# A change to a kernel

A Trainium2 kernel in raw Bass. Each change is traced through the code before it is run; then its result is given, and at the end why.

## The inputs

From the reference program:

~~~python
kernel_name = 'mk_xattn_ffn_d2_seqx_r4_84fd2f'
~~~

The reference program's inputs, by name, type and shape:

~~~text
x: float32 [8, 256, 256]
ctx_1024: float32 [8, 256, 256]
L0_xattn_ifgate_w: float32 [16, 768]
L0_xattn_ifgate_b: float32 [16]
L0_xattn_outnorm_w: float32 [256]
L0_ffn_w1: float32 [1024, 256]
L0_ffn_b1: float32 [1024]
L0_ffn_w2: float32 [256, 1024]
L0_ffn_b2: float32 [256]
L1_ffn_Wg: float32 [256, 8]
L1_ffn_bg: float32 [8]
L1_ffn_W1: float32 [8, 256, 1024]
L1_ffn_b1: float32 [8, 1024]
L1_ffn_W2: float32 [8, 1024, 256]
L1_ffn_b2: float32 [8, 256]
~~~

## The kernel

This version passes the check below. Parts that the changes do not touch are left out, as marked.

~~~python
import math
import numpy as np
import concourse.bass as bass
from concourse import mybir
from contextlib import ExitStack
F32, BF16, I32, U8 = mybir.dt.float32, mybir.dt.bfloat16, mybir.dt.int32, mybir.dt.uint8
ALU = mybir.AluOpType
ACT = mybir.ActivationFunctionType
AX = mybir.AxisListType
P = 128
B, S, D = 8, 256, 256
T = B * S
NT = T // P
TB = S // P
NC = D // P
NH, DH = 8, 32
NBH = B * NH
VH = DH + 1
# ... lines 19 to 21 left out
E, FE = 8, 1024
NF = FE // P
BLK = 128
BT = BLK // P
NBLK = (2 * T + E * (BLK - 1)) // BLK
# ... lines 27 to 32 left out
NG = T // GT
SW = S + P
HG = 4
VG = HG * VH
SPLIT_PIECES = 4
NQT = 4
# ... lines 39 to 45 stand in the diff
        self.eng, self.sem, self.base, self.n, self.entry = eng, sem, 0, 0, 0
    def __call__(self, ins):
        self.n += 1
        ins.then_inc(self.sem, 1)
        self.eng.wait_ge(self.sem, self.base + self.n)
    def enter(self):
        self.entry = self.base + self.n
    def loop(self, it, steps):
        self.base, self.n = self.entry + it * steps, 0
    def passed(self, steps):
        assert self.n == steps, (self.n, steps)
    def leave(self, its, steps):
        self.base, self.n = self.entry + its * steps, 0
class Space:
    def __init__(self, *pools):
        self.pools = [[p, 0, p.shape[1]] for p in pools]
    def cut(self, *shape, dt=F32, pool=None):
        n = int(np.prod(shape[1:]))
        words = (n + 1) // 2 if dt == BF16 else n
        for k, entry in enumerate(self.pools):
            view, at, size = entry
            if at + words <= size and pool in (None, k):
                entry[1] += words
                v = view[0:shape[0], at:at + words]
                break
        else:
            raise AssertionError(("no room", shape, [(a, s) for _, a, s in self.pools]))
        if dt != F32:
            v = v.bitcast(dt)
        if len(shape) > 2:
            names = "abcd"[:len(shape) - 1]
            v = v.rearrange(f"p ({' '.join(names)}) -> p {' '.join(names)}",
                            **{names[k]: shape[k + 1] for k in range(len(names) - 1)})
        return v
def row(view, i):
# ... lines 81 to 94 left out
def program(nc, A, out):
    cx = ExitStack()
    with cx:
        def sb(name, shape, dt=F32):
            return cx.enter_context(nc.sbuf_tensor(name, shape, dt))
        x_all = sb("x_all", [P, NT, D])
        vaug_t = sb("vaug", [P, NT * VA])
        region_t = sb("region", [P, NT * D])
# ... lines 103 to 122 left out
        vaug = vaug_t[:, :].rearrange("p (k n) -> p k n", k=NT)
        w2v = w2pair[:, :].rearrange("p (e f a n) -> p e f a n", e=E, f=NF, a=2)
        w2hi, w2lo = w2v[:, :, :, 0], w2v[:, :, :, 1]
# ... lines 126 to 137 stand in the diff
        def layer_stats(dve, chain, var_ready):
            for i in range(NT):
                last = dve.bn_stats(stats[:, i, :], x_all[:, i, :])
# ... lines 141 to 147 left out
        def split_piece(pool, n, k, casts):
# ... lines 149 to 158 left out
            pool.tensor_tensor(lo, src, hi, ALU.subtract).then_inc(w_split, 1)
# ... lines 160 to 163 left out
        def low_piece(pool, n, k, highs):
# ... lines 165 to 167 left out
            pool.tensor_tensor(w2lo[:, n - E, fs], wstage[:, piece(k)].rearrange("p (f n) -> p f n", n=D), w2hi[:, n - E, fs],
                               ALU.subtract).then_inc(w_split, 1)
        def load_piece(sp, n, k):
            if n:
                sp.wait_ge(w_split, (n - 1) * SPLIT_PIECES + k + 1)
            sp.dma_start(wstage[:, piece(k)], A["wall"][n, :, piece(k)]).then_inc(w_in[k], 16)
        space = Space(scratch, aux)
# ... lines 175 to 188 left out
        with ExitStack() as c:
            sem = lambda n: c.enter_context(nc.semaphore("g_" + n))
            x_in = [sem(f"x_in{q}") for q in range(NQT)]
            ctx_in, small_in = sem("ctx_in"), sem("small_in")
            kt_in = [sem("kt_in0"), sem("kt_in1")]
            made, ch, chp, cha = sem("made"), sem("dve_chain"), sem("pool_chain"), sem("act_chain")
# ... lines 195 to 213 left out
            with nc.Block() as block:
                @block.sync
                def _(sp):
                    xv = A["x"].rearrange("(k p) d -> p k d", p=P)
                    for q in range(NQT):
                        sp.dma_start(x_all[:, QT * q:QT * q + QT, :], xv[:, QT * q:QT * q + QT, :]).then_inc(x_in[q], 16)
                    for q in range(NQT):
                        sp.wait_ge(x_in[q], 16)
                    for k in range(NT):
                        sp.dma_start(vaug[:, k, :].rearrange("p (h c) -> p h c", h=NH)[:, :, 0:DH],
                                     A["ctx"][k * P:(k + 1) * P, :].rearrange("p (h c) -> p h c", h=NH)).then_inc(ctx_in, 16)
                    for k in range(SPLIT_PIECES):
                        load_piece(sp, 0, k)
                    sp.wait_ge(ctx_in, 16 * NT)
                @block.gpsimd
                def _(pool):
# ... lines 230 to 238 left out
                    chain(pool.affine_select(out=ident[:, :], in_=ident[:, :], compare_op=ALU.not_equal, fill=1.0, base=0,
                                             pattern=[[-1, P]], channel_multiplier=1))
# ... lines 241 to 247 left out
                    for hb in range(2):
                        for j in range(3):
                            v = sel[h, hb, j].rearrange("p (l r) -> p l r", l=4)[:, :, NH * j:NH * j + NH]
                            pool.affine_select(out=v, in_=v, compare_op=ALU.not_equal, fill=1.0, base=-32 * hb,
                                               pattern=[[-NH, 4], [-1, NH]], channel_multiplier=1)
# ... lines 253 to 256 left out
                    pool.affine_select(out=negm, in_=negm, compare_op=ALU.is_ge, fill=MASKED, base=0,
                                       pattern=[[0, HG], [1, P]], channel_multiplier=-1)
                    for l in range(4):
                        for j in range(3):
                            chain(pool.affine_select(out=pick, in_=pick, compare_op=ALU.not_equal, fill=1.0, base=-(32 * l + NH * j),
                                                     pattern=[[-1, NH]], channel_multiplier=1))
                    pool.tensor_copy(heads, pick.unsqueeze(2).broadcast_to([P, NH, P]))
                    chain(pool.memset(blk, 1.0))
                    chain(pool.affine_select(out=blk, in_=blk, compare_op=ALU.is_ge, fill=0.0, base=0,
                                             pattern=[[-DH, HG], [0, VH]], channel_multiplier=1))
                    pool.affine_select(out=blk, in_=blk, compare_op=ALU.is_ge, fill=0.0, base=DH - 1,
                                       pattern=[[DH, HG], [0, VH]], channel_multiplier=-1)
# ... lines 269 to 271 left out
                def _(pe):
# ... lines 273 to 318 left out
                def _(dve):
# ... lines 320 to 337 left out
                    for q in range(NQT):
                        dve.wait_ge(x_in[q], 16)
# ... lines 340 to 357 left out
                    dve.tensor_tensor(mr[h], L[h], M[h], ALU.subtract).then_inc(m_ready, 1)
# ... lines 359 to 362 left out
                    dve.tensor_tensor(mparts[h, 2], nM[h], mparts[h, 1], ALU.subtract).then_inc(mp_ready, 1)
# ... lines 364 to 369 left out
                def _(act):
                    chain = Chain(act, cha)
                    act.dma_start(wif, A["ifwT"].rearrange("(c p) n -> p c n", p=P)).then_inc(small_in, 16)
                    act.dma_start(ifb, A["ifb"]).then_inc(small_in, 16)
                    act.dma_start(gain, A["outnorm"].partition_broadcast(P)).then_inc(small_in, 16)
                    ctv = A["ctxT"].rearrange("(c p) t -> p c t", p=P)
                    for half in range(2):
                        n = slice(half * T // 2, (half + 1) * T // 2)
                        act.dma_start(kT[:, :, n], ctv[:, :, n]).then_inc(kt_in[half], 16)
                    for q in range(NQT):
                        n = slice(q * QT * P, (q + 1) * QT * P)
                        act.wait_ge(tp_ready, q + 1)
                        act.activation(qT[:, 0, n], tpp[:, q % 2, 0, :], ACT.Copy)
                        act.activation(qT[:, 1, n], tpp[:, q % 2, 1, :], ACT.Copy).then_inc(qt_ready, 1)
                    act.wait_ge(zb_ready, 1)
                    act.wait_ge(pre_ready, 1)
                    chain(act.activation(th, gp[:, 0:S], ACT.Tanh, bias=ifb, scale=1.0 / CAP))
                    act.preload_act_table_set("natural_log_exp_and_others")
                    chain(act.activation(ex[h], th[NBH:2 * NBH], ACT.Exp, scale=-CAP))
                    act.activation(soft[h], ex[h], ACT.Ln, bias=1.0).then_inc(lg_ready, 1)
                    act.wait_ge(m_ready, 1)
                    act.activation(tab[h, 0:S], mr[h], ACT.Exp)
                    act.activation(br[NBH:2 * NBH, 0:1], M[h, P - 1:P], ACT.Copy)
                    chain(act.activation(ex[h, 0:1], M[h, P - 1:P], ACT.Copy, scale=-1.0))
                    act.activation(tab[h, S:S + P], bb[h, 0:P], ACT.Exp, bias=ex[h, 0:1])
                    act.activation(tab[h, S + P:2 * S], M[h, P:S], ACT.Exp, bias=M[h, P - 1:P], scale=-1.0).then_inc(tab_ready, 1)
                    act.wait_ge(selm_ready, 1)
                    chain(act.activation(PM, selp[:, :, :], ACT.Copy))
        space = Space(aux, region)
# ... lines 399 to 406 left out
        with ExitStack() as c:
            sem = lambda n: c.enter_context(nc.semaphore("m_" + n))
            kp_ready, st_ready, st_read, o_ready, o_read = sem("kp_ready"), sem("st_ready"), sem("st_read"), sem("o_ready"), sem("o_read")
            arg_ready, exp_done, s_ready, mul_done = sem("arg_ready"), sem("exp_done"), sem("s_ready"), sem("mul_done")
            pv_done, pv0_read, pv1_read, sq_done, y_ready, y_used, ch, chp = (sem("pv_done"), sem("pv0_read"), sem("pv1_read"), sem("sq_done"),
                                                                      sem("y_ready"), sem("y_used"), sem("dve_chain"), sem("pool_chain"))
            ms_ready, ln_ready, rs_ready = sem("ms_ready"), sem("ln_ready"), sem("rs_ready")
            raw_in, bias_in, weight_steps, tot_ready, rw_ready = sem("raw_in"), sem("bias_in"), sem("weight_steps"), sem("tot_ready"), sem("rw_ready")
# ... lines 415 to 421 left out
            pvp = c.enter_context(nc.psum_tensor("pvp", [P, TB, 512], F32))
# ... lines 423 to 443 left out
            yp, unread = pvp[:, 0, 0:D], pvp[:, 1, :]
# ... lines 445 to 457 left out
            NU = 4
# ... lines 459 to 461 left out
            BANK = (1, 0, 1, 1)
            with nc.Block() as block:
                @block.sync
                def _(sp):
                    for b in range(B):
                        for k in range(SPLIT_PIECES):
                            load_piece(sp, b + 1, k)
                        for q in ((0,), (1, 2, 3))[b] if b < 2 else ():
                            src = A[("w1T", "w2T")[q // 2]]
                            if q < 2:
                                sp.dma_start(raw[q], src[q * P:(q + 1) * P, :]).then_inc(raw_in, 16)
                            else:
                                sp.dma_start(raw[q].rearrange("p (c f) -> p c f", c=NF0 // 2),
                                             src[(q - 2) * F0 // 2:(q - 1) * F0 // 2, :].rearrange("(c p) f -> p c f", p=P)).then_inc(raw_in, 16)
                        if b == 2:
                            sp.dma_start(b1bc, A["b1"].partition_broadcast(P)).then_inc(bias_in, 16)
                        if b == 3:
                            sp.dma_start(b2bc, A["b2"].partition_broadcast(P)).then_inc(bias_in, 16)
                    for n in range(E + 1, 2 * E):
                        for k in range(SPLIT_PIECES):
                            load_piece(sp, n, k)
                @block.tensor
                def _(pe):
# ... lines 485 to 499 left out
                    def decay(n):
                        b, i, g = n // NU, n % NU // 2, n % 2
                        at, rows, hb = BANK[n % NU], slice(32 * (b % 4), 32 * (b % 4) + 32), b // 4
# ... lines 503 to 534 left out
                    def totals():
                        pe.wait_ge(weight_steps, 4)
                        pe.wait_ge(pv1_read, TOT_AT // NU)
                        pe.matmul(pvp[:, 1, VA:VA + 4], ones_f[:, :], asum, start=True, stop=True).then_inc(tot_ready, 1)
# ... lines 539 to 609 left out
                def _(act):
# ... lines 611 to 620 left out
                    def roots(b):
# ... lines 622 to 624 left out
                        act.activation(rs, ln_, ACT.Exp, scale=-0.5).then_inc(rs_ready, 1)
# ... lines 626 to 629 left out
                    def rounded_quarter(q):
                        src, _ = quarter(q)
# ... lines 632 to 637 left out
                    def centred(i):
# ... lines 639 to 641 left out
                        act.activation(xc[:, i % NXC], x_all[:, i], ACT.Identity, bias=nmean[:, i:i + 1]).then_inc(xc_ready, 1)
# ... lines 643 to 662 left out
                    for n in range(UN):
# ... lines 664 to 667 left out
                        for k in range(HG):
                            at = b * NH + HG * g + k
# ... lines 670 to 703 left out
                def _(pool):
# ... lines 705 to 761 left out
                def _(dve):
# ... lines 763 to 809 left out
                    def weight_means():
                        dve.wait_ge(tot_ready, 1)
                        chain(dve.tensor_reduce(mw, pvp[:, 1, VA:VA + 4].rearrange("p (w h) -> p w h", w=2), AX.X, ALU.add))
                        chain(dve.tensor_scalar(mw, mw, 1.0 / (D * F0), 1e-5, ALU.mult, ALU.max))
                        dve.reciprocal(rw, mw).then_inc(rw_ready, 1)
                    def row_stats(b):
                        tiles = slice(TB * b, TB * b + TB)
# ... lines 817 to 824 left out
                        dve.tensor_scalar(vv[:, tiles], mv[:, tiles, 1], 1.0 + 1e-5, 1e-10, ALU.mult, ALU.add).then_inc(vv_ready, 1)
# ... lines 826 to 829 left out
                    def first_scale(i):
# ... lines 831 to 837 left out
                        dve.reciprocal(col(k1, i), col(top1, i)).then_inc(k1_ready, 1)
                        chain(dve.tensor_scalar(col(s1, i), col(top1, i), rm1[:, i:i + 1], None, ALU.mult))
                    def first_copied(i):
# ... lines 841 to 843 left out
                        dve.tensor_scalar(qTb[:, i % 2], tqp, MAGIC, None, ALU.subtract).then_inc(qt_ready, 1)
# ... lines 845 to 852 left out
                    def result(i):
                        dve.wait_ge(out_ready, i + 1)
                        dve.scalar_tensor_tensor(x_all[:, i], yp, col(s2, i), x_all[:, i], ALU.mult, ALU.add).then_inc(y_done, 1)
                    def second_scale(i):
# ... lines 857 to 861 left out
                        dve.reciprocal(col(k2, i), col(top2, i)).then_inc(k2_ready, 1)
# ... lines 863 to 897 left out
                    for j in range(NT + 2):
# ... lines 899 to 908 left out
                        if j < NT:
                            second_scale(j)
# ... lines 911 to 921 stand in the diff
            sem = lambda n: c.enter_context(nc.semaphore("l_" + n))
            ch, chp, cha = sem("dve_chain"), sem("pool_chain"), sem("act_chain")
# ... lines 924 to 927 left out
            ek_ready, yk_ready, y4k_ready, pk_ready = sem("ek_ready"), sem("yk_ready"), sem("y4k_ready"), sem("pk_ready")
            s_ready, w_ready, o_ready, x_done = sem("s_ready"), sem("w_ready"), sem("o_ready"), sem("x_done")
# ... lines 930 to 937 stand in the diff
            sps = c.enter_context(nc.psum_tensor("csp", [P, 512], F32))
            ops = c.enter_context(nc.psum_tensor("cop", [P, TB, 512], F32))
            tn = c.enter_context(nc.psum_tensor("rtp", [P, NC, S], F32))
            lp = c.enter_context(nc.psum_tensor("rlp", [P, 2, 512], F32))
            rk = c.enter_context(nc.psum_tensor("rrk", [P, 512], F32))
            H = NC * S
            dmask = space.cut(P, SW)
            xc = space.cut(P, TB, D)
            exq, upq, pq = space.cut(P, H), space.cut(P, H), space.cut(P, H)
            exk, upk, pk = space.cut(P, 2, H), space.cut(P, 2, H), space.cut(P, 2, H)
            wt = space.cut(P, SW)
            den = space.cut(P, TB)
            xs = space.cut(P, 2, TB, D)
            xT = space.cut(P, NC, S)
            zeros = space.cut(P, PW, dt=BF16)
            zero_at = space.cut(P, E, dt=I32)
            packed = space.cut(P, NPK, TB, PW // 2)
            packed_b = flat(packed).bitcast(BF16).rearrange("p (u n) -> p u n", u=NPK * TB)
            packed_t = packed.rearrange("p b t n -> p (b t) n")
            wg = space.cut(P, NC, E)
# ... lines 958 to 960 left out
            lg, eq, pri, lg2, R = (space.cut(P, 4, E) for _ in range(5))
            A12 = space.cut(P, 2, 4, E)
            RA = space.cut(P, 2, 4, E)
# ... lines 964 to 970 stand in the diff
            oneb = space.cut(P, P, dt=BF16)
            cnt, nb, na, nb2 = (space.cut(P, E) for _ in range(4))
            jj = space.cut(P, NBLK, E)
            jc = flat(xT)[:, 0:NBLK * E].rearrange("p (j e) -> p j e", j=NBLK)
            be, st = space.cut(P, NBLK), space.cut(P, NBLK)
            GROUPS = ((0, 4), (4, 4), (8, 2), (10, 2), (12, 2), (14, 2))
            last_batch = [(t0 + n) // TB - 1 for t0, n in GROUPS]
# ... lines 978 to 985 stand in the diff
            def tiles_of(b):
                return slice(TB * b, TB * b + TB)
            with nc.Block() as block:
                @block.sync
                def _(sp):
                    ctv = A["ctxT"].rearrange("(c p) t -> p c t", p=P)
                    def load(m):
                        if m >= 2:
                            sp.wait_ge(pk_ready, m - 1)
                        sp.dma_start(upk[:, m % 2].rearrange("p (c t) -> p c t", c=NC), ctv[:, :, m * S:(m + 1) * S]).then_inc(k_in[m % 2], 16)
                    load(0)
                    load(1)
                    sp.dma_start(wg, A["wg"].rearrange("(c p) e -> p c e", p=P)).then_inc(small_in, 16)
                    sp.dma_start(bg, A["bg"].partition_broadcast(P)).then_inc(small_in, 16)
                    sp.dma_start(b1T, A["eb1"]).then_inc(small_in, 16)
# ... lines 1001 to 1006 stand in the diff
                    sp.wait_ge(zero_in, 16 * (E + 1))
                @block.gpsimd
                def _(pool):
                    chain = Chain(pool, chp)
                    def roots(q):
                        n = slice(QT * q, QT * q + QT)
# ... lines 1013 to 1019 left out
                    def low_part(b):
                        u = slice(TB * (b % NPK), TB * (b % NPK) + TB)
                        pool.wait_ge(hi_ready, b + 1)
                        pool.tensor_tensor(packed_b[:, u, D:2 * D], xs[:, b % 2], packed_b[:, u, 0:D], ALU.subtract).then_inc(lo_ready, 1)
                    def scatter(b):
# ... lines 1025 to 1030 stand in the diff
                            for kx in range(2):
                                pool.indirect_dma_start(row_buf[:, :], bass.IndirectOffsetOnAxis(ap=slot[:, kx, i:i + 1], axis=0),
                                                        packed_b[:, TB * (b % NPK) + t, :], None).then_inc(moved[b % NPK], 16)
                    def squared_roots(b):
                        n = tiles_of(b)
                        pool.wait_ge(v2_ready, b + 1)
                        pool.tensor_tensor(rr[:, n], veps[:, n], mhalf[:, 0:TB], ALU.pow).then_inc(r2_ready, 1)
                    pool.iota(dmask[:, 0:S], pattern=[[1, S]], base=0, channel_multiplier=-1, allow_small_or_imprecise_dtypes=True).then_inc(dt_ready, 1)
                    roots(0)
                    pool.wait_ge(dx_ready, 1)
                    chain(pool.affine_select(out=dmask[:, 0:P], in_=dmask[:, 0:P], compare_op=ALU.is_ge, fill=0.0, base=0,
                                             pattern=[[1, P]], channel_multiplier=-1))
                    pool.tensor_copy(dmask[:, S:SW], dmask[:, 0:P]).then_inc(dm_ready, 1)
                    pool.memset(oneb, 1.0)
                    pool.memset(zeros, 0.0).then_inc(made, 1)
                    chain(pool.memset(trib, 1.0))
                    pool.affine_select(out=trib, in_=trib, compare_op=ALU.is_gt, fill=0.0, base=0, pattern=[[1, P]],
# ... lines 1048 to 1055 stand in the diff
                            keys(j)
                        if 2 <= j <= B + 1:
# ... lines 1058 to 1070 left out
                    for u in range(NPK):
                        pool.wait_ge(moved[u], 16 * 2 * TB * (B // NPK))
                @block.scalar
                def _(act):
                    def key_exponents(m):
                        act.wait_ge(k_in[m % 2], 16 * (m // 2) + 16)
                        if m >= 2:
                            act.wait_ge(pk_ready, m - 1)
# ... lines 1079 to 1084 stand in the diff
                        act.wait_ge(sq, 2 * m + 1)
                        act.activation(exk[:, m % 2], exk[:, m % 2], ACT.Square).then_inc(y4k_ready, 1)
                    sq = sem("squares")
                    act.wait_ge(dt_ready, 1)
                    act.activation(dmask[:, 0:S], dmask[:, 0:S], ACT.Exp, scale=LOG_FORGET).then_inc(dx_ready, 1)
                    key_exponents(0)
                    for j in range(ENDS):
# ... lines 1092 to 1098 left out
                        if 2 <= j <= B + 1:
# ... lines 1100 to 1102 left out
                            if b >= NPK:
                                act.wait_ge(moved[b % NPK], 16 * 2 * TB * (b // NPK))
                            act.activation(packed_b[:, u, 0:D], xs[:, b % 2], ACT.Copy).then_inc(hi_ready, 1)
# ... lines 1106 to 1110 left out
                        if 2 <= j <= B + 1:
                            b = j - 2
                            act.wait_ge(tn_ready, b + 1)
                            if b:
                                act.wait_ge(l_ready, b)
# ... lines 1116 to 1123 stand in the diff
                    def rank(g):
                        t0, n = GROUPS[g]
                        pe.wait_ge(c_ready, g + 1)
                        if g:
                            pe.wait_ge(slot_ready, g)
                        pe.matmul(rk[:, 0:n * E], trib, flat(Cb[:, t0:t0 + n]), start=True, stop=False)
# ... lines 1130 to 1136 left out
                        last.then_inc(rank_ready, 1)
                    for j in range(ENDS):
# ... lines 1139 to 1168 left out
                        if 1 <= j <= B:
                            b = j - 1
                            pe.wait_ge(w_ready, b + 1)
                            if b:
                                pe.wait_ge(x_done, b)
# ... lines 1174 to 1176 left out
                            pe.matmul(ops[:, 1, 0:VA], wt[:, S:SW], v1, start=False, stop=True).then_inc(o_ready, 1)
# ... lines 1178 to 1181 left out
                        if 2 <= j <= B + 1:
                            b = j - 2
                            g = group_of[b]
                            t0 = GROUPS[g][0]
# ... lines 1186 to 1190 left out
                            for t in range(TB):
                                at = (TB * b + t - t0) * E
# ... lines 1193 to 1196 left out
                    pe.wait_ge(slot_ready, len(GROUPS))
                    for t in range(NT):
                        last = pe.matmul(rk[:, 0:E], oneb, Cb[:, t], start=(t == 0), stop=(t == NT - 1))
                    last.then_inc(tot_ready, 1)
                @block.vector
                def _(dve):
                    chain = Chain(dve, ch)
                    def stats_of(tiles, ready):
# ... lines 1205 to 1210 left out
                        dve.tensor_scalar(veps[:, tiles], mv[:, tiles, 1], LN_EPS, None, ALU.add).then_inc(ready, 1)
# ... lines 1212 to 1248 left out
                    def attended(b):
# ... lines 1250 to 1256 left out
                        last.then_inc(x_done, 1)
                        dve.wait_ge(x_done, b + 1)
# ... lines 1259 to 1265 left out
                    def choose(g):
                        t0, n = GROUPS[g]
                        tiles = slice(t0, t0 + n)
# ... lines 1269 to 1273 left out
                        dve.wait_ge(lg_read, g + 1)
                        one_hot(lg[:, 0:n], m1[:, tiles], pos[:, 0:n], A12[:, 0, 0:n], n)
# ... lines 1276 to 1281 stand in the diff
                        chain(dve.tensor_tensor(R[:, 0:n], rk[:, 0:n * E].rearrange("p (k e) -> p k e", k=n),
                                                first_row.unsqueeze(1).broadcast_to([P, n, E]), ALU.add))
                        chain(dve.tensor_tensor(RA[:, :, 0:n], A12[:, :, 0:n], R[:, 0:n].unsqueeze(1).broadcast_to([P, 2, n, E]), ALU.mult))
                        chain(dve.tensor_reduce(slot_f[:, :, 0:n], RA[:, :, 0:n], AX.X, ALU.add))
                        dve.tensor_copy(slot[:, :, t0:t0 + n], slot_f[:, :, 0:n]).then_inc(slot_ready, 1)
                    first_stats(0)
                    keys(0)
                    for j in range(ENDS):
# ... lines 1290 to 1305 left out
                        if j in chosen_in and chosen_in[j] >= 2:
                            choose(chosen_in[j])
                        if 1 <= j <= B:
# ... lines 1309 to 1315 stand in the diff
                    chain(dve.tensor_scalar(nb, cnt, 0.5 / BLK - 0.5, MAGIC, ALU.add, ALU.add))
                    chain(dve.tensor_scalar(nb, nb, MAGIC, None, ALU.subtract))
# ... lines 1318 to 1327 left out
                    dve.tensor_scalar(nth_e, be, float(E - 1), -1.0, ALU.min, ALU.mult)
                    chain(dve.tensor_tensor(jc, jc, nb.unsqueeze(1).broadcast_to([P, NBLK, E]), ALU.mult))
                    chain(dve.tensor_reduce(st, jc, AX.X, ALU.add))
                    chain(dve.tensor_tensor(st, jj[:, :, 0], st, ALU.subtract))
                    dve.tensor_scalar(nth_e, nth_e, float(E), None, ALU.add)
# ... lines 1333 to 1355 stand in the diff
            hlo = space.cut(P, 3, NF * BLK, dt=BF16, pool=1)
            b2bc = space.cut(P, E, D, pool=3)
            tpp = c.enter_context(nc.psum_tensor("etp", [P, NC, 2, BLK], BF16))
            hp = c.enter_context(nc.psum_tensor("ehp", [P, 2, NF, BLK], F32))
            yp = c.enter_context(nc.psum_tensor("eyp", [P, 2, 512], F32))
# ... lines 1361 to 1364 left out
            with nc.Block() as block:
                @block.sync
                def _(sp):
                    def load(j):
                        if j >= NX:
                            sp.wait_ge(tp_ready, j - NX + 1)
                            sp.wait_ge(at_ready, j - NX + 1)
                        at = sp.value_load(row_at[0:1, j:j + 1], min_val=0, max_val=E * RS)
                        sp.dma_start(xg[:, j % NX], row_buf[bass.ds(at, BLK), :]).then_inc(x_in[j % NX], 16)
                    load(0)
                    load(1)
                    sp.dma_start(b2bc.rearrange("p e n -> p (e n)"), A["eb2"].partition_broadcast(P)).then_inc(b_in, 16)
                    load(2)
                    for j in range(NBLK):
                        if j + 3 < NBLK:
                            load(j + 3)
                    sp.wait_ge(b_in, 16)
                @block.tensor
                def _(pe):
                    def transposes(j):
                        pe.wait_ge(x_in[j % NX], 16 * (j // NX) + 16)
# ... lines 1386 to 1406 left out
                    def w1(k, part):
                        base = (w1hi_at, w1lo_at)[part] + W1_LAST
# ... lines 1409 to 1424 left out
                    def second_step(i, f, at):
                        if f == 0 and i >= 2:
                            pe.wait_ge(ys_ready, i - 1)
# ... lines 1428 to 1463 left out
                def _(act):
                    def gelu(j):
                        e = act.value_load(block_e[0:1, j:j + 1], min_val=0, max_val=E - 1)
                        for q in range(2):
                            act.wait_ge(h_ready, 2 * j + q + 1)
                            if j >= 2:
                                act.wait_ge(lo_done, 2 * (j - 2) + q + 1)
                            for f in range(FH * q, FH * q + FH):
                                last = act.activation(hf[:, j % 2, f * BLK:(f + 1) * BLK], hp[:, j % 2, f, :], ACT.Gelu,
                                                      bias=b1T[:, bass.ds(e * NF + f, 1)])
                            last.then_inc(gelu_done, 1)
                    for j in range(NBLK):
# ... lines 1476 to 1481 stand in the diff
                        for q in range(2):
                            n = slice(q * HB, (q + 1) * HB)
                            pool.wait_ge(gelu_done, 2 * j + q + 1)
                            gate(pool)
# ... lines 1486 to 1510 stand in the diff
                            dve.wait_ge(h_ready, 2 * (j - 2) + 2)
                        dve.tensor_copy(xT[:, j % 2], tpp[:, :, :, :]).then_inc(xt_ready, 1)
                        destination(j)
                    def low(j):
                        for q in range(2):
                            n = slice(q * HB, (q + 1) * HB)
                            dve.wait_ge(hi_done, 2 * j + q + 1)
                            dve.tensor_tensor(hlo[:, j % 3, n], hf[:, j % 2, n], hhi[:, j % 3, n], ALU.subtract).then_inc(lo_done, 1)
                    def result(i):
# ... lines 1520 to 1528 stand in the diff
                    for j in range(NBLK + 3):
                        if j >= 3:
                            result(j - 3)
                        if 1 <= j <= NBLK:
                            low(j - 1)
# ... lines 1534 to 1571 stand in the diff
def kernel(x, ctx_1024, L0_xattn_ifgate_w, L0_xattn_ifgate_b, L0_xattn_outnorm_w, L0_ffn_w1, L0_ffn_b1, L0_ffn_w2, L0_ffn_b2,
           L1_ffn_Wg, L1_ffn_bg, L1_ffn_W1, L1_ffn_b1, L1_ffn_W2, L1_ffn_b2):
# ... lines 1574 to 1596 left out
~~~

## The check

Each version is built for the chip and then run in the instruction-level simulator with its race detector on. The run must end, and the outputs must be finite and agree with the reference within bounds. A version can fail by a data race, a semaphore race, a deadlock, NaN or inf, wrong values, a read of memory that it has not written, or a refusal by the build. The simulator fills memory that was never written with NaN and refuses most reads of bytes that still belong to an earlier tile.

## Change 1, to the kernel above

~~~diff
--- before.py
+++ after.py
@@ -39,7 +39,7 @@
 QT = NT // NQT
 MASKED = -30000.0
 RS = T + BLK
-META = 2
+META = 3
 PW = 2 * D + 2 * META
 class Chain:
     def __init__(self, eng, sem):
@@ -126,12 +126,13 @@
         scratch = w2pair[:, :].bitcast(F32)
         region, aux, vaug_flat = region_t[:, :], aux_t[:, :], vaug_t[:, :]
         row_buf = nc.dram_tensor("row_buf", [E * RS + BLK, PW], BF16, kind="Internal").ap()
-        y_buf = nc.dram_tensor("y_buf", [NBLK * BLK + 2 * T, D], F32, kind="Internal").ap()
+        y_sum = nc.dram_tensor("y_sum", [BLK + T, D], F32, kind="Internal").ap()
         w_in = [cx.enter_context(nc.semaphore(f"w_in{k}")) for k in range(SPLIT_PIECES)]
         w_split = cx.enter_context(nc.semaphore("w_split"))
         w_high = cx.enter_context(nc.semaphore("w_high"))
         w_chain = cx.enter_context(nc.semaphore("w_chain"))
         zero_in = cx.enter_context(nc.semaphore("zero_in"))
+        x_out = cx.enter_context(nc.semaphore("x_out"))
         passed_gate = cx.enter_context(nc.semaphore("passed_gate"))
         def gate(pool):
             pool.sem_inc(passed_gate, 1)
@@ -911,11 +912,10 @@
                         if j + 2 < NT:
                             first_copied(j + 2)
         space = Space(aux, wstage[:, :], region)
-        wgt = [space.cut(P, NT) for _ in range(2)]
         block_e = space.cut(P, NBLK, dt=I32)
         row_at = space.cut(P, NBLK, dt=I32)
         nth_e = space.cut(P, NBLK)
-        spare = space.cut(P, NBLK)
+        spare = space.cut(P, 1)
         b1T = space.cut(P, E * NF)
         routing_at = [p[1] for p in space.pools]
         with ExitStack() as c:
@@ -930,8 +930,8 @@
             v2_ready, r2_ready, xn_ready, hi_ready, lo_ready, tn_ready, xt_ready, l_ready, lg_read = (
                 sem("v2_ready"), sem("r2_ready"), sem("xn_ready"), sem("hi_ready"), sem("lo_ready"), sem("tn_ready"), sem("xt_ready"),
                 sem("l_ready"), sem("lg_read"))
-            c_ready, rank_ready, slot_ready, tot_ready, end_ready, ex_ready = (
-                sem("c_ready"), sem("rank_ready"), sem("slot_ready"), sem("tot_ready"), sem("end_ready"), sem("ex_ready"))
+            c_ready, rank_ready, slot_ready, tot_ready, end_ready, ex_ready, gap_ready = (
+                sem("c_ready"), sem("rank_ready"), sem("slot_ready"), sem("tot_ready"), sem("end_ready"), sem("ex_ready"), sem("gap_ready"))
             NPK = 4
             moved = [sem(f"moved{u}") for u in range(NPK)]
             tp = c.enter_context(nc.psum_tensor("ctp", [P, NC, S], F32))
@@ -964,7 +964,7 @@
             pos = space.cut(P, 4)
             slot_f = space.cut(P, 2, 4)
             slot = space.cut(P, 2, NT, dt=I32)
-            m1, m2, gap, e2, g1 = (space.cut(P, NT) for _ in range(5))
+            m1, m2, gap = (space.cut(P, NT) for _ in range(3))
             meta = space.cut(P, META, NT)
             Cb = space.cut(P, NT, E, dt=BF16)
             trib = space.cut(P, P, dt=BF16)
@@ -978,8 +978,9 @@
             chosen_in = {bl + 3: g for g, bl in enumerate(last_batch)}
             group_of = [g for g, (t0, n) in enumerate(GROUPS) for _ in range(n // TB)]
             ENDS = B + 3
+            first_late = len(GROUPS) - 2
             def clear_tails(eng, experts):
-                eng.wait_ge(end_ready, 2)
+                eng.wait_ge(end_ready, 1)
                 for e in experts:
                     at = eng.value_load(zero_at[0:1, e:e + 1], min_val=e * RS, max_val=e * RS + T)
                     eng.dma_start(row_buf[bass.ds(at, BLK), :], zeros).then_inc(zero_in, 16)
@@ -1001,6 +1002,10 @@
                     for m in range(2, B):
                         load(m)
                     sp.wait_ge(made, 1)
+                    sp.dma_start(y_sum[0:BLK, :], zeros[:, 0:2 * D].bitcast(F32)).then_inc(x_out, 16)
+                    for b in range(B):
+                        sp.wait_ge(x_done, b + 1)
+                        sp.dma_start(y_sum[BLK + b * S:BLK + (b + 1) * S, :].rearrange("(t p) d -> p t d", p=P), x_all[:, tiles_of(b)]).then_inc(x_out, 16)
                     sp.dma_start(row_buf[E * RS:E * RS + BLK, :], zeros).then_inc(zero_in, 16)
                     sp.wait_ge(small_in, 48)
                     clear_tails(sp, range(0, E, 2))
@@ -1025,6 +1030,7 @@
                         g = group_of[b]
                         u = slice(TB * (b % NPK), TB * (b % NPK) + TB)
                         pool.wait_ge(slot_ready, g + 1)
+                        pool.wait_ge(ex_ready, g + 1)
                         chain(pool.tensor_copy(packed_t[:, u, D:D + META], meta[:, :, tiles_of(b)].rearrange("p a n -> p n a")))
                         for t in range(TB):
                             i = TB * b + t
@@ -1048,8 +1054,8 @@
                                        channel_multiplier=-1)
                     pool.iota(low, pattern=[[-1, E]], base=E, channel_multiplier=0, allow_small_or_imprecise_dtypes=True)
                     pool.iota(first_row, pattern=[[RS, E]], base=0, channel_multiplier=0, allow_small_or_imprecise_dtypes=True)
-                    pool.iota(meta[:, 0], pattern=[[P, NT]], base=NBLK * BLK, channel_multiplier=1, allow_small_or_imprecise_dtypes=True)
-                    pool.iota(spare, pattern=[[BLK, NBLK]], base=0, channel_multiplier=1, allow_small_or_imprecise_dtypes=True)
+                    pool.iota(meta[:, 0], pattern=[[P, NT]], base=BLK, channel_multiplier=1, allow_small_or_imprecise_dtypes=True)
+                    pool.iota(spare, pattern=[[0, 1]], base=0, channel_multiplier=1, allow_small_or_imprecise_dtypes=True)
                     pool.iota(jj, pattern=[[1, NBLK], [0, E]], base=0, channel_multiplier=0, allow_small_or_imprecise_dtypes=True).then_inc(made, 1)
                     for j in range(ENDS + 1):
                         if j < B:
@@ -1079,6 +1085,10 @@
                         act.activation(exk[:, m % 2], upk[:, m % 2], ACT.Exp).then_inc(cha, 1)
                         act.wait_ge(cha, m + 1)
                         act.activation(upk[:, m % 2], upk[:, m % 2], ACT.Relu).then_inc(ek_ready, 1)
+                    def ratios(g):
+                        t0, n = GROUPS[g]
+                        act.wait_ge(gap_ready, g + 1)
+                        act.activation(meta[:, 2, t0:t0 + n], gap[:, t0:t0 + n], ACT.Exp).then_inc(ex_ready, 1)
                     def key_powers(m):
                         act.wait_ge(yk_ready, m + 1)
                         act.activation(exk[:, m % 2], upk[:, m % 2], ACT.Square).then_inc(sq, 1)
@@ -1116,8 +1126,10 @@
                             act.activation(xT, tn[:, :, :], ACT.Copy).then_inc(xt_ready, 1)
                         if j + 1 < B:
                             key_exponents(j + 1)
-                    act.wait_ge(end_ready, 1)
-                    act.activation(e2, gap, ACT.Exp).then_inc(ex_ready, 1)
+                        if j in chosen_in and chosen_in[j] < first_late:
+                            ratios(chosen_in[j])
+                    for g in range(first_late, len(GROUPS)):
+                        ratios(g)
                     clear_tails(act, range(1, E, 2))
                 @block.tensor
                 def _(pe):
@@ -1276,6 +1288,7 @@
                         chain(dve.scalar_tensor_tensor(lg2[:, 0:n], A12[:, 0, 0:n], LOWEST, lg[:, 0:n], ALU.mult, ALU.add))
                         one_hot(lg2[:, 0:n], m2[:, tiles], meta[:, 1, tiles], A12[:, 1, 0:n], n)
                         dve.tensor_tensor(Cb[:, tiles], A12[:, 0, 0:n], A12[:, 1, 0:n], ALU.add).then_inc(c_ready, 1)
+                        dve.tensor_tensor(gap[:, tiles], m2[:, tiles], m1[:, tiles], ALU.subtract).then_inc(gap_ready, 1)
                     def slots(g):
                         t0, n = GROUPS[g]
                         dve.wait_ge(rank_ready, g + 1)
@@ -1309,7 +1322,6 @@
                             attended(j - 1)
                         if j in chosen_in:
                             slots(chosen_in[j])
-                    dve.tensor_tensor(gap, m2, m1, ALU.subtract).then_inc(end_ready, 1)
                     dve.wait_ge(tot_ready, 1)
                     dve.tensor_tensor(zero_at, rk[:, 0:E], first_row, ALU.add).then_inc(end_ready, 1)
                     chain(dve.tensor_scalar(cnt, rk[:, 0:E], float(BLK - 1), 1.0 / BLK, ALU.add, ALU.mult))
@@ -1333,23 +1345,19 @@
                     chain(dve.tensor_scalar(st, st, float(BLK), None, ALU.mult))
                     chain(dve.scalar_tensor_tensor(st, be, float(RS), st, ALU.mult, ALU.add))
                     chain(dve.tensor_scalar(row_at, st, float(E * RS), None, ALU.min))
-                    dve.wait_ge(ex_ready, 1)
-                    chain(dve.tensor_scalar(g1, e2, 1.0, None, ALU.add))
-                    chain(dve.reciprocal(wgt[0], g1))
-                    chain(dve.tensor_tensor(wgt[1], e2, wgt[0], ALU.mult))
         with ExitStack() as c:
             sem = lambda n: c.enter_context(nc.semaphore("e_" + n))
             tp_ready, xt_ready, gelu_done, hi_done, lo_done = sem("tp_ready"), sem("xt_ready"), sem("gelu_done"), sem("hi_done"), sem("lo_done")
             h_ready, m2_done, ys_ready, b_in, at_ready, ch = sem("h_ready"), sem("m2_done"), sem("ys_ready"), sem("b_in"), sem("at_ready"), sem("dve_chain")
             NX, NY, NA = 4, 3, 6
-            x_in, y_out = [sem(f"x_in{u}") for u in range(NX)], [sem(f"y_out{u}") for u in range(NY)]
+            x_in, y_added = [sem(f"x_in{u}") for u in range(NX)], sem("y_added")
             space = Space(aux, vaug_flat, region, wstage[:, :])
             space.pools[0][1], space.pools[1][1] = routing_at[0], 0
             xg_f = space.cut(P, NX, PW // 2, pool=0)
             xg = flat(xg_f).bitcast(BF16).rearrange("p (u n) -> p u n", u=NX)
             xT = space.cut(P, 2, NC, 2, BLK, dt=BF16, pool=0)
             ys = space.cut(P, NY, D, pool=0)
-            side = space.cut(P, NA, pool=0)
+            second, ratio, share, gate_w = (space.cut(P, NA, pool=0) for _ in range(4))
             y_at = space.cut(P, NA, dt=I32, pool=0)
             hf = space.cut(P, 2, NF * BLK, pool=2)
             hhi = space.cut(P, 3, NF * BLK, dt=BF16, pool=1)
@@ -1476,6 +1484,7 @@
                         gelu(j)
                 @block.gpsimd
                 def _(pool):
+                    pool.wait_ge(x_out, 16 * (B + 1))
                     def high(j):
                         if j >= 3:
                             pool.wait_ge(m2_done, j - 2)
@@ -1486,25 +1495,30 @@
                             pool.tensor_copy(hhi[:, j % 3, n], hf[:, j % 2, n]).then_inc(hi_done, 1)
                     def store(i):
                         pool.wait_ge(ys_ready, i + 1)
-                        pool.indirect_dma_start(y_buf[:, :], bass.IndirectOffsetOnAxis(ap=y_at[:, i % NA:i % NA + 1], axis=0),
-                                                ys[:, i % NY], None).then_inc(y_out[i % NY], 16)
+                        if i:
+                            pool.wait_ge(y_added, 16 * i)
+                        pool.indirect_dma_start(y_sum[:, :], bass.IndirectOffsetOnAxis(ap=y_at[:, i % NA:i % NA + 1], axis=0),
+                                                ys[:, i % NY], None, compute_op=ALU.add).then_inc(y_added, 16)
                     for j in range(NBLK + 3):
                         if j < NBLK:
                             high(j)
                         if j >= 3:
                             store(j - 3)
-                    for v in range(NY):
-                        pool.wait_ge(y_out[v], 16 * len(range(v, NBLK, NY)))
+                    pool.wait_ge(y_added, 16 * NBLK)
                 @block.vector
                 def _(dve):
                     chain = Chain(dve, ch)
                     def destination(j):
-                        v = j % NA
+                        v = slice(j % NA, j % NA + 1)
                         if j >= NA:
-                            dve.wait_ge(y_out[(j - NA) % NY], 16 * ((j - NA) // NY + 1))
-                        chain(dve.tensor_scalar(side[:, v:v + 1], xg_f[:, j % NX, D + 1:D + 2], nth_e[:, j:j + 1], float(T), ALU.is_equal, ALU.mult))
-                        dve.scalar_tensor_tensor(y_at[:, v:v + 1], side[:, v:v + 1], xg_f[:, j % NX, D:D + 1], spare[:, j:j + 1], ALU.add,
-                                                 ALU.max).then_inc(at_ready, 1)
+                            dve.wait_ge(y_added, 16 * (j - NA + 1))
+                        row = xg_f[:, j % NX, D:D + META]
+                        dve.tensor_tensor(y_at[:, v], row[:, 0:1], spare, ALU.max)
+                        dve.tensor_scalar(second[:, v], row[:, 1:2], nth_e[:, j:j + 1], None, ALU.is_equal)
+                        chain(dve.tensor_scalar(ratio[:, v], row[:, 2:3], 1.0, None, ALU.add))
+                        dve.tensor_scalar(gate_w[:, v], row[:, 2:3], -1.0, second[:, v], ALU.add, ALU.mult).then_inc(at_ready, 1)
+                        chain(dve.reciprocal(share[:, v], ratio[:, v]))
+                        chain(dve.tensor_scalar(gate_w[:, v], gate_w[:, v], 1.0, share[:, v], ALU.add, ALU.mult))
                     def evacuate(j):
                         dve.wait_ge(tp_ready, j + 1)
                         if j >= 2:
@@ -1520,9 +1534,11 @@
                         e = dve.value_load(block_e[0:1, i:i + 1], min_val=0, max_val=E - 1)
                         dve.wait_ge(m2_done, i + 1)
                         if i >= NY:
-                            dve.wait_ge(y_out[i % NY], 16 * (i // NY))
+                            dve.wait_ge(y_added, 16 * (i - NY + 1))
+                        w = gate_w[:, i % NA:i % NA + 1]
                         chain(dve.tensor_tensor(ys[:, i % NY], yp[:, i % 2, 0:D], b2bc[:, bass.ds(e, 1)].rearrange("p a n -> p (a n)"), ALU.add))
-                        dve.tensor_tensor(ys[:, i % NY], yp[:, i % 2, D:2 * D], ys[:, i % NY], ALU.add).then_inc(ys_ready, 1)
+                        chain(dve.tensor_tensor(ys[:, i % NY], yp[:, i % 2, D:2 * D], ys[:, i % NY], ALU.add))
+                        dve.tensor_scalar(ys[:, i % NY], ys[:, i % NY], w, None, ALU.mult).then_inc(ys_ready, 1)
                     evacuate(0)
                     evacuate(1)
                     dve.wait_ge(b_in, 16)
@@ -1534,38 +1550,19 @@
                         if j + 2 < NBLK:
                             evacuate(j + 2)
         with ExitStack() as c:
-            NGR, GR = 8, NT // 8
-            sem = lambda n: c.enter_context(nc.semaphore("o_" + n))
-            got, done, stored, ch = [sem(f"read{k}") for k in range(NGR)], sem("done"), sem("stored"), sem("dve_chain")
-            space = Space(region, vaug_flat)
-            yg = [space.cut(P, 2, GR, D) for _ in range(NGR)]
-            yv = y_buf[NBLK * BLK:NBLK * BLK + 2 * T, :].rearrange("(a k p) d -> p a k d", a=2, p=P)
+            stored = [c.enter_context(nc.semaphore(f"o_stored{k}")) for k in range(2)]
+            H = T // 2
             with nc.Block() as block:
+                def copy_out(eng, k):
+                    eng.dma_start(out[k * H:(k + 1) * H, :].rearrange("(a r) d -> a (r d)", a=P),
+                                  y_sum[BLK + k * H:BLK + (k + 1) * H, :].rearrange("(a r) d -> a (r d)", a=P)).then_inc(stored[k], 16)
+                    eng.wait_ge(stored[k], 16)
+                @block.sync
+                def _(sp):
+                    copy_out(sp, 0)
                 @block.scalar
                 def _(act):
-                    for g in range(NGR):
-                        act.dma_start(yg[g][:, 1], yv[:, 1, g * GR:(g + 1) * GR, :]).then_inc(got[g], 16)
-                @block.vector
-                def _(dve):
-                    chain = Chain(dve, ch)
-                    for g in range(NGR):
-                        dve.wait_ge(got[g], 32)
-                        for kx in range(2):
-                            for t in range(GR):
-                                i = g * GR + t
-                                last = dve.scalar_tensor_tensor(x_all[:, i], yg[g][:, kx, t], wgt[kx][:, i:i + 1], x_all[:, i], ALU.mult, ALU.add)
-                            if kx == 0:
-                                chain(last)
-                        last.then_inc(done, 1)
-                @block.sync
-                def _(sp):
-                    xo = out.rearrange("(k p) d -> p k d", p=P)
-                    for g in range(NGR):
-                        sp.dma_start(yg[g][:, 0], yv[:, 0, g * GR:(g + 1) * GR, :]).then_inc(got[g], 16)
-                    for g in range(NGR):
-                        sp.wait_ge(done, g + 1)
-                        sp.dma_start(xo[:, g * GR:(g + 1) * GR, :], x_all[:, g * GR:(g + 1) * GR, :]).then_inc(stored, 16)
-                    sp.wait_ge(stored, 16 * NGR)
+                    copy_out(act, 1)
 _SHAPES = {"x": (T, D), "ctx": (T, D), "ctxT": (D, T), "ifwT": (3 * D, 2 * NH), "ifb": (P, 1), "outnorm": (D,),
            "w1T": (D, F0), "w2T": (F0, D), "b1": (F0,), "b2": (D,), "wg": (D, E), "bg": (E,),
            "wall": (2 * E, P, NC * FE), "eb1": (P, E * NF), "eb2": (E * D,)}
~~~

### Trace

**Step 1. The hunks in order.**
- `META` 2→3, so `PW` goes from 516 to 518.
- DRAM `y_buf` becomes `y_sum[BLK+T, D]`, and semaphore `x_out` is new.
- `wgt` goes; `spare` shrinks to one column.
- `gap_ready` is new; `e2` and `g1` go.
- `first_late` = 4; `clear_tails` waits `end_ready` 1 instead of 2.
- The sync queue fills `y_sum` from `zeros` and `x_all`.
- `scatter` also waits `ex_ready`; the two iotas (`meta[:, 0]`, `spare`) change.
- ACT gains `ratios(g)`; DVE computes `gap` per group.
- The expert block gets `y_added`, `second`, `ratio`, `share` and `gate_w`, an accumulating `store`, and a scaled `result`.
- The last block becomes two DRAM copies.

**Step 2. Layout of META = 3.** A packed row has 259 fp32 words. `packed_t[:, u, D:D + META]` is words 256..258, the last three. `zeros` and `row_buf` have `PW` columns, and `xg_f` has `PW // 2`. In `xg_f`, `row = xg_f[:, j % NX, D:D + META]` reads the same three words. The widths agree.

**Step 3. Space.** The permanent cuts lose 32 words (`wgt`) and 38 (`spare`, with NBLK = 5112//128 = 39). The routing cuts change by +16 for `meta`, −32 for `e2`/`g1`, +1 for `zeros` and +8 for `packed`. In the expert block, aux gains 4 for `xg_f` and 18 for the four small tiles, against a start that can only drop. The growth is small; the size of aux is on a line left out.

**Step 4. Filling y_sum.** `zeros[:, 0:2 * D].bitcast(F32)` is 512 bf16 = 256 fp32, matching D. `made` reaches 1 at `pool.memset(zeros, 0.0).then_inc(made, 1)`, so the bytes are written before the read. For each b, `sp.wait_ge(x_done, b + 1)` precedes the read of tiles 2b and 2b+1. Row BLK + 256b + 128t + p receives `x_all[p, 2b+t]`. The iota gives `BLK + 128·i + p`, the same row, at most 2175 of 2176. `x_out` ends at 9·16 = 144, and the pool waits `16 * (B + 1)` = 144 before any `store`. Only a full total is awaited, so no partial count can satisfy it.

**Step 5. Does sp stall something?** Its key loads are all issued before the new waits. Only `clear_tails` and the zero DMA come later, and `zero_in` is awaited only by sp at its end. `end_ready` is now incremented once, by the write of `zero_at`, so the wait of 1 covers exactly that write.

**Step 6. Can ratios deadlock?** `last_batch` = 1,3,4,5,6,7, so `chosen_in` = {4:0, 6:1, 7:2, 8:3, 9:4, 10:5}. ACT runs groups 0 to 3 at the ends of j = 4, 6, 7, 8, and groups 4 and 5 after the loop. ACT's own wait on `moved` starts at b = 4 (j = 6) and needs scatter(0), whose `ex_ready` 1 was given at j = 4. At j = 8, b = 6 needs scatter(2), group 1, given at j = 6. At j = 9, b = 7 needs scatter(3), also group 1. Groups 4 and 5 serve batches 6 and 7, whose scatters no ACT wait needs. `gap_ready` comes from `choose`, ahead of `slots`. The pool's exact scatter slot is left out; the printed dependencies hold no cycle.

**Step 7. Is meta complete at the pack?** `meta[:, 1]` is covered by `slot_ready`, `meta[:, 2]` by `ex_ready` g+1, and `meta[:, 0]`, written by the pool itself before the loop, by `made` 2, which the DVE awaits ahead of its first `slot_ready`. `gap` is written from `m1` and `m2` at the end of `choose`; the body of `one_hot` is left out.

**Step 8. The gate formula.** For a second choice, (e−1)·1+1 = e, times 1/(1+e). For a first choice, 0+1, times 1/(1+e). With e = exp(m2−m1) these are the two softmax weights. A zero row has ratio 1, `second` 0 (as `nth_e` ≥ 1) and weight 1, and it goes to row max(0, p) = p < 128. Real rows start at 128 and are distinct within a block, so no index repeats within one DMA, which the Trainium skill's DMA page requires of an accumulating scatter.

**Step 9. Same-engine reads in `destination`.** Is `second` finished when it is used as a scalar? The chained `ratio` write follows it on the strict FIFO DVE and is awaited. `gate_w`'s first write is followed by the chained reciprocal, then `gate_w` is reread. The last read of `row` carries `at_ready`, which `load(j)` awaits before overwriting `xg`. All four row reads lie at or before that increment.

**Step 10. Expert ring counts.** `store(i)` waits `16 * i`, so accumulates run one at a time on one semaphore, and repeated adds to a token or spare row cannot overlap. `result(i)` waits 16(i−2), which is store i−3; `destination(j)` waits 16(j−5), which is store j−6. At DVE trip j, `evacuate(j+2)` needs store(j−4), whose `result(j-4)` ran a trip before. The pool reaches it after high(j−1), fed by `evacuate(j-1)` at trip j−3. No cycle. `gate_w` has six slots and its last reader is earlier.

**Step 11. Reuse of zeros.** The DMA from `zeros` to `y_sum` increments only `x_out`, awaited only by the pool in the expert block. Could `hf`, `b2bc` or `xg` overwrite `zeros` first? Its place depends on the size of aux, which is left out. sp ends on all of `zero_in`, whose first DMA leaves `zeros` later on the same queue with the same 128-partition split. That closes the hazard on the chip. How the detector counts it is not shown, so some risk of B stays.

**Step 12. Output.** Removing the last block drops the waits `got`, `done` and `stored`. The pool's `y_added` 16·39 precedes the block end, and each copy is awaited on its own semaphore. Both sides are [128, 2048] contiguous halves. `H` is rebound only after the routing block has been built.

**Step 13. Weighing.** No certain fault was found. The riskiest new access is the accumulating scatter to `y_sum`; `pool.wait_ge(x_out, 16 * (B + 1))` and `pool.wait_ge(y_added, 16 * i)` close it. The residual risk is the `zeros` read of step 11. The forecast is that the version should pass.

Verdict before the run: it passes the check (chance of passing: 77 in 100).

### Result

The version produced NaN or inf.

~~~text
NonfiniteError: region has 1 nan elements, 0.0015082046332046332%
~~~

## Trying a fix

One NaN at 0.0015082046332046332 % gives a region of 66304 elements, which is 128 × 518: one BLK by `PW` transfer, counted in bf16. One NaN is not a whole column, which has 128 elements. `ratios` writes fp32 `Exp` results to `meta[:, 2]`, and `packed_t` packs their raw words. The scatter from `packed_b` and the load into `xg` then carry each word as two bf16 elements. A low half between 0x7F81 and 0x7FFF, for instance, is a bf16 NaN, although the fp32 ratio is finite. `META = 3` brought in this word; the earlier row and choice numbers likely had harmless low halves. A repair must move rows with a type valid for every word. With fp32 a bf16 pair takes its exponent from its finite high half, and the ratio keeps full precision. The buffer, both zero writes, the scatter and the load change together.

~~~diff
--- before.py
+++ after.py
@@ -126,5 +126,5 @@
         scratch = w2pair[:, :].bitcast(F32)
         region, aux, vaug_flat = region_t[:, :], aux_t[:, :], vaug_t[:, :]
-        row_buf = nc.dram_tensor("row_buf", [E * RS + BLK, PW], BF16, kind="Internal").ap()
+        row_buf = nc.dram_tensor("row_buf", [E * RS + BLK, PW // 2], F32, kind="Internal").ap()
         y_sum = nc.dram_tensor("y_sum", [BLK + T, D], F32, kind="Internal").ap()
         w_in = [cx.enter_context(nc.semaphore(f"w_in{k}")) for k in range(SPLIT_PIECES)]
@@ -984,5 +984,5 @@
                 for e in experts:
                     at = eng.value_load(zero_at[0:1, e:e + 1], min_val=e * RS, max_val=e * RS + T)
-                    eng.dma_start(row_buf[bass.ds(at, BLK), :], zeros).then_inc(zero_in, 16)
+                    eng.dma_start(row_buf[bass.ds(at, BLK), :], zeros.bitcast(F32)).then_inc(zero_in, 16)
             def tiles_of(b):
                 return slice(TB * b, TB * b + TB)
@@ -1007,5 +1007,5 @@
                         sp.wait_ge(x_done, b + 1)
                         sp.dma_start(y_sum[BLK + b * S:BLK + (b + 1) * S, :].rearrange("(t p) d -> p t d", p=P), x_all[:, tiles_of(b)]).then_inc(x_out, 16)
-                    sp.dma_start(row_buf[E * RS:E * RS + BLK, :], zeros).then_inc(zero_in, 16)
+                    sp.dma_start(row_buf[E * RS:E * RS + BLK, :], zeros.bitcast(F32)).then_inc(zero_in, 16)
                     sp.wait_ge(small_in, 48)
                     clear_tails(sp, range(0, E, 2))
@@ -1037,5 +1037,5 @@
                             for kx in range(2):
                                 pool.indirect_dma_start(row_buf[:, :], bass.IndirectOffsetOnAxis(ap=slot[:, kx, i:i + 1], axis=0),
-                                                        packed_b[:, TB * (b % NPK) + t, :], None).then_inc(moved[b % NPK], 16)
+                                                        packed_t[:, TB * (b % NPK) + t, :], None).then_inc(moved[b % NPK], 16)
                     def squared_roots(b):
                         n = tiles_of(b)
@@ -1379,5 +1379,5 @@
                             sp.wait_ge(at_ready, j - NX + 1)
                         at = sp.value_load(row_at[0:1, j:j + 1], min_val=0, max_val=E * RS)
-                        sp.dma_start(xg[:, j % NX], row_buf[bass.ds(at, BLK), :]).then_inc(x_in[j % NX], 16)
+                        sp.dma_start(xg_f[:, j % NX], row_buf[bass.ds(at, BLK), :]).then_inc(x_in[j % NX], 16)
                     load(0)
                     load(1)
~~~

Each row still has 1036 bytes, now moved as 259 fp32 words, so no transfer reads half of the ratio as a number. Finite bf16 pairs and zeros stay finite in this view. Offsets, semaphore counts and space totals are unchanged. The new risks are a left-out use of `row_buf` as bf16 and a view that refuses the bitcast. The read of `zeros` from step 11, or a fault in the expert block, may still be hidden behind the NaN. A pass is likely. Chance of passing: 84 in 100.

The patched version passed the check.

The run confirms that moving the rows as fp32 ends the non-finite report, with no second fault behind it; the patched version was not run on a chip. The patch only quiets the check: it moves the same bytes under another dtype. It gives up no overlap and no part of the change. The cause's "A repair must move rows with a type valid for every word" is too strong: ratios rounded so that their low halves are zero would avoid the pattern, at a loss of precision.

## Why change 1 failed

A move that is checked as bf16 needs every 16-bit half of its words to be finite as bf16. This follows from the message, the code and the passing run. About 1 arbitrary low half in 256 has an all-ones exponent, so about 8 among 2048 ratios.

Before the change the metadata was safe by value. `meta[:, 0]` held integers up to 4992 + 2047 = 7039, whose fp32 low 11 bits are zero.

Apart from a float32r destination, which always casts, the Trainium skill's DMA page places a cast only where source and destination dtypes differ.

On a chip. Only the checker objects to this; by the code and the pages no harm to the result on a chip follows (not run).

The trace in hindsight. Step 2 stopped short; its widths are right. It counted three words and ended "The widths agree", without asking in which dtype those words travel.

`meta[:, 1]` was also safe: its comparison with `nth_e` shows that it holds the second choice's expert as a small integer (the body of `one_hot` is left out), and a small integer has a zero low half. An `Exp` result has no such property, and step 8 treated it only as a number in a formula.

Step 13 then named the accumulating scatter and the `zeros` read as the risks; no NaN route was considered. The check of the patched version reported neither. The counts in steps 3, 4 and 10 hold on recount.

To carry over. When a change packs a new fp32 value into a row that is moved as bf16, check the value's low 16 bits as a bf16 pattern. Small integers pass, but an arbitrary fraction can look like NaN or inf to this simulator, so either declare the move in a dtype in which every element is finite, here fp32, or keep the low half harmless.
